# A change to a kernel

A Trainium2 kernel in raw Bass. Each change is traced through the code before it is run; then its result is given, and at the end why.

## The inputs

From the reference program:

~~~python
kernel_name = 'mk_prb_d1_jaxref_r8_855086'
_drawn_inputs = setup_inputs
def setup_inputs(seed: int=0):
    np.random.seed(seed)
    _w = jnp.asarray
    def _L0_attn_setup():
        import jax, jax.numpy as jnp
        import numpy as np
        DIM = 128
        NUM_HEADS = 16
        key = jax.random.key(seed)
        k_x, k_qw, k_qb, k_pw, k_pb = jax.random.split(key, 5)
        x = jax.random.normal(k_x, (2, 256, DIM), dtype=jnp.float32)
        s = 1.0 / np.sqrt(DIM)
        qkv_w = jax.random.uniform(k_qw, (3 * DIM, DIM), minval=-s, maxval=s, dtype=jnp.float32)
        qkv_b = jax.random.uniform(k_qb, (3 * DIM,), minval=-s, maxval=s, dtype=jnp.float32)
        proj_w = jax.random.uniform(k_pw, (DIM, DIM), minval=-s, maxval=s, dtype=jnp.float32)
        proj_b = jax.random.uniform(k_pb, (DIM,), minval=-s, maxval=s, dtype=jnp.float32)
        return {'x': x, 'qkv_w': qkv_w, 'qkv_b': qkv_b, 'proj_w': proj_w, 'proj_b': proj_b}
    _L0_attn_in = _L0_attn_setup()
    def _L0_ffn_setup():
        import jax, jax.numpy as jnp
        import numpy as np
        B, T, D, H, E, TOPK = (2, 256, 128, 512, 8, 2)
        def sq_relu(x):
            return jnp.square(jax.nn.relu(x))
        key = jax.random.key(seed)
        ks = jax.random.split(key, 6)
        s = 0.02
        return {'x': jax.random.normal(ks[0], (B, T, D), dtype=jnp.float32), 'W_router': jax.random.normal(ks[1], (D, E), dtype=jnp.float32) * s, 'W_up': jax.random.normal(ks[2], (E, D, H), dtype=jnp.float32) * s, 'W_down': jax.random.normal(ks[3], (E, H, D), dtype=jnp.float32) * s, 'W_sh_up': jax.random.normal(ks[4], (D, H), dtype=jnp.float32) * s, 'W_sh_down': jax.random.normal(ks[5], (H, D), dtype=jnp.float32) * s}
    _L0_ffn_in = _L0_ffn_setup()
    _d = {'L0_attn_x': _L0_attn_in['x'], 'L0_attn_qkv_w': _L0_attn_in['qkv_w'], 'L0_attn_qkv_b': _L0_attn_in['qkv_b'], 'L0_attn_proj_w': _L0_attn_in['proj_w'], 'L0_attn_proj_b': _L0_attn_in['proj_b'], 'L0_ffn_W_router': _L0_ffn_in['W_router'], 'L0_ffn_W_up': _L0_ffn_in['W_up'], 'L0_ffn_W_down': _L0_ffn_in['W_down'], 'L0_ffn_W_sh_up': _L0_ffn_in['W_sh_up'], 'L0_ffn_W_sh_down': _L0_ffn_in['W_sh_down']}
    _x0 = _d['L0_attn_x']
    _d['L0_attn_x'] = jax.random.normal(jax.random.fold_in(jax.random.key(seed), 1), (16, 256, 128), dtype=_x0.dtype)
    del _x0
    return _d
def setup_inputs(seed=0):
    import zlib
    import numpy as np
    out = dict(_drawn_inputs(seed))
    spreads = {}
    factors = {'L0_ffn_W_router': 3.229, 'L0_ffn_W_up': 3.105, 'L0_ffn_W_down': 2.84}
    for name, (base, spread) in spreads.items():
        noise = np.random.default_rng([zlib.crc32(name.encode()), seed]).standard_normal(out[name].shape)
        drawn = base * np.exp(spread * noise) if base else spread * noise
        out[name] = jnp.asarray(drawn.astype(out[name].dtype))
    for name, factor in factors.items():
        out[name] = (out[name] * factor).astype(out[name].dtype)
    return out
~~~

## The kernel

This version passes the check below. Parts that the changes do not touch are left out, as marked.

~~~python
from contextlib import ExitStack
import concourse.bass as bass
from concourse import mybir
F32 = mybir.dt.float32
F32R = mybir.dt.float32r
I32 = mybir.dt.int32
ALU = mybir.AluOpType
ACT = mybir.ActivationFunctionType
AX_X = mybir.AxisListType.X
P = 128
B, T, D = 16, 256, 128
NH, HD = 16, 8
GROUPS, LANES = 4, 4
TT = T // P
TILES = B * TT
E, H = 8, 512
HC = H // P
FFNS = E + 1
SCALE = HD ** -0.5
EPS = 1e-5
SLOTS = 8
VW = HD + 1
CHUNK = 4
CHUNKS = TILES // CHUNK
PART = [8, 16, 24]
QLO, KLO = 1, 2
NU = 16
NC = 2
NT = TILES * 2 + E
PAIRS = NT // 2
LATE = FFNS - 4
ROUTED_AT = 6
FILL = {4: ("up", 0), 8: ("up", 1), 15: ("down", 0)}
PREPARE = {(-2, 5): 1, (-2, 6): 2, (-2, 7): 3, (-1, 0): 4, (-1, 2): 5, (-1, 4): 6, (-1, 6): 7}
FINAL = {13: ((12, 5),), 14: ((13, 5),), 15: ((14, 5),), 16: ((15, 5),)}
def build(nc, x, wqkvT, bqkv, wprojT, bproj, w_router, w_up, w_down, w_sup, w_sdown, slots, results, out):
    with ExitStack() as ctx:
        def sb(name, shape, dt=F32):
            return ctx.enter_context(nc.sbuf_tensor(name, shape, dt))
        def bank(name):
            return ctx.enter_context(nc.psum_tensor(name, [P, 512], F32))
        def sem(name):
            return ctx.enter_context(nc.semaphore(name))
        X = sb("X", [P, TILES, D])
# ... lines 45 to 51 left out
        wsh = sb("wsh", [P, 3 * D], F32R)
        wsl = sb("wsl", [P, 3 * D], F32R)
        Wp = sb("Wp", [P, D])
        Wr = sb("Wr", [P, E])
        ident = sb("ident", [P, P])
# ... lines 57 to 59 left out
        BVP = sb("BVP", [P, 2 * D])
# ... lines 61 to 75 left out
        G = sb("G", [P, 2, 2 * TT, D])
        xch = sb("xch", [P, 2, T], F32R)
        xcl = sb("xcl", [P, 2, T], F32R)
# ... lines 79 to 83 left out
        V = sb("V", [P, 2, TT, NH * VW + 32 - VW + 1])
        PT = sb("PT", [P, 4, 512])
        Mx = sb("Mx", [P, 2, TT, LANES, 2])
        NM = sb("NM", [8, 2, T], F32R)
        OS = sb("OS", [P, 2, 2, T])
        rs = sb("rs", [P, 2, 2 * TT * LANES])
        AN = sb("AN", [P, TT, D])
        AT = sb("AT", [P, T])
        R = sb("R", [P, 2 * T])
# ... lines 93 to 102 left out
        def table(k):
            w = TILES * E
            return Dn[:, LATE:].rearrange("p e c d -> p (e c d)")[:, k * w:k * w + w].rearrange("p (t e) -> p t e", e=E)
# ... lines 106 to 108 left out
        pbank = bank("pbank")
        wbank = bank("wbank")
# ... lines 111 to 166 left out
        s_ant = sem("s_ant")
        s_y = sem("s_y")
        s_mt = sem("s_mt")
        s_p01 = sem("s_p01")
        s_p23 = sem("s_p23")
        s_vps = sem("s_vps")
        s_e = sem("s_e")
        s_t01 = sem("s_t01")
        s_t23 = sem("s_t23")
        s_nm = sem("s_nm")
        s_os = sem("s_os")
        s_at = sem("s_at")
        s_r = sem("s_r")
        s_mx = sem("s_mx")
        s_qk01 = sem("s_qk01")
        s_qk23 = sem("s_qk23")
        s_v = sem("s_v")
        s_rs = sem("s_rs")
        s_nrm = sem("s_nrm")
# ... lines 186 to 189 left out
        s_res = sem("s_res")
# ... lines 191 to 194 left out
        s_out = sem("s_out")
        def wait(eng, s, n):
            if not (isinstance(n, int) and n <= 0):
                eng.wait_ge(s, n)
        def batches(body, eng, after=None, routed=None):
# ... lines 200 to 213 left out
        def steps(step, eng):
            for p in (-1, 0, 1):
                step(p, 0, p)
            with eng.Fori(0, (PAIRS - 4) // 4) as i:
                for c in range(2, 6):
                    step(i * 4 + c, i, c)
            for p in range(PAIRS - 2, PAIRS + 1):
                step(p, 0, p)
        def has(p):
            return not isinstance(p, int) or 0 <= p < PAIRS
        def at(b, n):
            return isinstance(b, int) and b == n
        def chunk_at(b, j):
            return PREPARE.get((b, j)) if isinstance(b, int) else None
        def finals(b):
            first = (b - (ROUTED_AT + 1)) * 2
            return FINAL[b] if isinstance(b, int) else ((first, 5), (first + 1, 6))
        block = ctx.enter_context(nc.Block())
        @block.sync
        def _(sp):
            xv = x.rearrange("b (t p) d -> p (b t) d", p=P)
            ov = out.rearrange("b (t p) d -> p (b t) d", p=P)
            def tokens(k, t0, t1):
                sp.dma_start(X[:, t0:t1, :], xv[:, t0:t1, :]).then_inc(s_x[k], 16)
# ... lines 238 to 245 left out
            tokens(4, 24, 32)
            sp.dma_start(Wp[:], wprojT).then_inc(s_w[4], 16)
            sp.dma_start(Dn[:, 0], w_sdown.rearrange("(c p) d -> p c d", p=P)).then_inc(s_dn0, 16)
            sp.wait_ge(s_qz, 1)
            def residual(b, r):
                sp.dma_start(xr[:, r, :].rearrange("p (t d) -> p t d", t=TT),
                             xv[:, bass.ds(b * TT, TT), :]).then_inc(s_xrl[r], 16)
            def spread(n, r, done):
                for q in range(LANES):
                    sp.dma_start(Qb[32 * q:32 * q + 32, r, 2 * n:2 * n + 2, q, :].bitcast(F32),
                                 Qd[32 * q:32 * q + 32, 2 * n:2 * n + 2, :].bitcast(F32)).then_inc(done, 16)
            def maxima(n, r, done):
                for q in range(LANES):
                    sp.dma_start(Qb[32 * q:32 * q + 1, r, 2 * n:2 * n + 2, q, :].bitcast(F32),
                                 NM[2 * q:2 * q + 2, n, :].bitcast(F32)).then_inc(done, 16)
            def body(b, r, F, A, N, Q, S):
                if A:
                    sp.wait_ge(s_nm, 2 * b + 2)
                    maxima(1, r, s_nmB)
                if N:
                    sp.wait_ge(s_qk23, 2 * (b + 1) + 1)
                    spread(1, 1 - r, s_qb23)
                    sp.wait_ge(s_nm, 2 * (b + 1) + 1)
                    maxima(0, 1 - r, s_nmA)
                if Q:
                    sp.wait_ge(s_qk01, 2 * (b + 2) + 1)
                    spread(0, r, s_qb01)
                if N:
                    if F:
                        sp.wait_ge(s_res, b)
                    residual(b + 1, 1 - r)
                if S:
                    for c, _ in finals(b):
                        store(c)
            def store(c):
                sp.wait_ge(s_fin, c + 1)
                sp.dma_start(ov[:, bass.ds(c * TT, TT), :], X[:, bass.ds(c * TT, TT), :]).then_inc(s_out, 16)
# ... lines 283 to 286 left out
                def load(q, slot):
                    rows_ = slots[bass.ds(q * 2 * P, 2 * P), :].rearrange("(k p) d -> p k d", p=P)
                    sp.dma_start(xs[:, 2 * slot:2 * slot + 2, :], rows_).then_inc(s_xs[slot], 16)
                def load_next(q, slot):
                    sp.wait_ge(s_xt, q + 1)
                    load(q + 4, slot)
                def store_result(q, r):
                    sp.wait_ge(s_ys, q + 1)
                    rows_ = results[bass.ds(q * 2 * P, 2 * P), :].rearrange("(k p) d -> p k d", p=P)
                    sp.dma_start(rows_, ys[:, 2 * r:2 * r + 2, :]).then_inc(s_yst[r], 16)
# ... lines 297 to 309 left out
            def after(b):
                if b == 1:
                    sp.wait_ge(s_tex, 2)
                    for e in range(LATE - 1, E):
                        sp.dma_start(Dn[:, e + 1], w_down[e].rearrange("(c p) d -> p c d", p=P)).then_inc(s_dn, 16)
# ... lines 315 to 317 left out
        def _(pool):
            nc.gpsimd.memset(ident[:], 0.0).then_inc(s_id, 1)
            pool.wait_ge(s_id, 1)
            nc.gpsimd.affine_select(out=ident[:], in_=ident[:], compare_op=ALU.not_equal, fill=1.0, base=0,
# ... lines 322 to 331 left out
            def selectors():
                nc.gpsimd.memset(sel, 1.0).then_inc(s_sel, 1)
                pool.wait_ge(s_sel, 1)
                nc.gpsimd.affine_select(out=sel[:, 0, :], in_=sel[:, 0, :], compare_op=ALU.is_gt, fill=0.0, base=0,
                                        pattern=[[1, P]], channel_multiplier=-1).then_inc(s_sel, 1)
                nc.gpsimd.iota(thr[:], pattern=[[P, TILES]], base=0, channel_multiplier=0,
                               allow_small_or_imprecise_dtypes=True).then_inc(s_sel, 1)
                nc.gpsimd.iota(tix[:], pattern=[[1, NT]], base=0, channel_multiplier=0,
                               allow_small_or_imprecise_dtypes=True).then_inc(s_sel, 1)
            def fetch(b, r):
                nc.gpsimd.tensor_copy(xch[:, r, :], xTh[:, b * T:b * T + T].bitcast(F32)).then_inc(s_xc, 1)
                nc.gpsimd.tensor_copy(xcl[:, r, :], xTl[:, b * T:b * T + T].bitcast(F32)).then_inc(s_xc, 1)
            def add_bias(b, r):
                pool.wait_ge(s_xrl[r], 16 * (b // 2 + 1))
                x2 = xr[:, r, :].rearrange("p (t d) -> p t d", t=TT)
                nc.gpsimd.tensor_tensor(x2, x2, BVP[:, D:].unsqueeze(1).to_broadcast([P, TT, D]),
                                        ALU.add).then_inc(s_xrb, 1)
            def dispatch(tiles):
                for t in tiles:
                    r, n = t // TT % 2, t // TT // 2
                    if t % TT == 0 and n:
                        pool.wait_ge(s_scat[r], 64 * n)
                    for k in range(2):
                        pool.indirect_dma_start(
                            out=slots, out_offset=bass.IndirectOffsetOnAxis(ap=pos[:, k, t:t + 1], axis=0),
                            in_=X[:, t, :], in_offset=None).then_inc(s_scat[r], 16)
            def collect(c):
                if c >= 2:
                    pool.wait_ge(s_fin, c - 1)
                for k in range(2):
                    for t in range(TT):
                        pool.indirect_dma_start(
                            out=G[:, c % 2, k * TT + t, :], out_offset=None, in_=results,
                            in_offset=bass.IndirectOffsetOnAxis(ap=pos[:, k, c * TT + t:c * TT + t + 1], axis=0),
                        ).then_inc(s_G[c % 2], 16)
            def split_upper(experts):
                for e in experts:
                    k = (e - 1) % 2
                    pool.wait_ge(s_u[k], 16 * ((e + 1) // 2))
                    nc.gpsimd.tensor_copy(Uh[:, e, :], raw[k][:]).then_inc(s_uh, 1)
                    pool.wait_ge(s_uh, e + 1)
                    nc.gpsimd.tensor_tensor(Ul[:, e, :], raw[k][:], Uh[:, e, :].bitcast(F32),
                                            ALU.subtract).then_inc(s_ul, 1)
                    if e + 2 < FFNS:
                        pool.wait_ge(s_ul, e + 1)
                        load_upper(e + 2)
            def load_upper(e):
                k = (e - 1) % 2
                pool.dma_start(raw[k][:], w_up[e - 1]).then_inc(s_u[k], 16)
# ... lines 381 to 417 left out
        def _(act):
            def high_part(c):
                act.wait_ge(s_xnT, c + 1)
                nc.scalar.activation(xTh[:, 512 * c:512 * c + 512], tbank[c % 2][:], ACT.Copy).then_inc(s_hi, 1)
            def roots(k, t0, t1):
                act.wait_ge(s_stat, k)
                nc.scalar.activation(nrm[:, 1, t0:t1], nrm[:, 0, t0:t1], ACT.Sqrt).then_inc(s_sq, 1)
# ... lines 425 to 430 left out
            def after(b):
                if b == -2:
                    act.wait_ge(s_zs, 1)
                    half = NT * P // 2
                    for k in range(2):
                        act.dma_start(slots[k * half:k * half + half].rearrange("(p t) d -> p t d", p=P),
                                      zeros[:].unsqueeze(1).to_broadcast([P, NT // 2, D])).then_inc(s_zero, 16)
                    for e in range(LATE - 1):
                        act.dma_start(Dn[:, e + 1], w_down[e].rearrange("(c p) d -> p c d", p=P)).then_inc(s_dn, 16)
# ... lines 440 to 443 left out
            def ffn(b, k):
                if k in FILL and FILL[k][0] == "up":
                    n = FILL[k][1]
                    act.wait_ge(s_up, b * NC + n + 1)
                    wait(act, s_h, b * NC + n)
                    nc.scalar.activation(R[:], fbank[:], ACT.Relu).then_inc(s_r, 1)
                    act.wait_ge(s_r, b * NC + n + 1)
                    wait(act, s_dwn, b)
                    nc.scalar.activation(hT[:, 2 * n:2 * n + 2, :].rearrange("p c m -> p (c m)"), R[:],
                                         ACT.Square).then_inc(s_h, 1)
            def partial(b, r, n, qk, produced, s_t, freed):
                act.wait_ge(produced, 2 * b + qk + 1)
                wait(act, freed[0], freed[1])
                for g in range(2):
                    ins = nc.scalar.activation(tmp[:, qk, g, :], pbank[:, g * T:g * T + T], ACT.Identity,
                                               bias=bias[:, 10 + 4 * qk + 2 * n + g:11 + 4 * qk + 2 * n + g],
                                               scale=bias[:, 8 + qk:9 + qk])
                ins.then_inc(s_t, 1)
            def keep_output(b, n):
                act.wait_ge(s_pv, b * 8 + 4 * n + 4)
                wait(act, s_tr, 2 * b + n - 1)
                nc.scalar.activation(OS[:, n], obank[:].rearrange("p (g q) -> p g q", g=2), ACT.Copy).then_inc(s_os, 1)
            def keep_maxima(b, n, loaded):
                act.wait_ge(s_mt, 2 * b + n + 1)
                wait(act, loaded, 64 * b)
                nc.scalar.activation(NM[:, n, :], wbank[0:8, 0:T], ACT.Copy).then_inc(s_nm, 1)
            def body(b, r, F, A, N, Q, S):
                for j in range(SLOTS):
                    for u in (2 * j, 2 * j + 1):
                        if A:
                            act.wait_ge(s_st, b * NU + u + 1)
                            wait(act, s_pv, b * 8 + j - 1)
                            nc.scalar.activation(PT[:, u % 4, :], tbank[u % 2][:], ACT.Exp, scale=SCALE).then_inc(s_e, 1)
                        if F and u == 2:
                            keep_output(b - 1, 1)
                        if A and u == 10:
                            keep_output(b, 0)
                    if N and j < 2:
                        partial(b + 1, 1 - r, 1, j, s_p23, s_t23, (s_qk01, 2 * (b + 1) + j + 1))
                    if Q and j in (4, 5):
                        partial(b + 2, r, 0, j - 4, s_p01, s_t01, (s_qk23, 2 * (b + 1) + j - 3))
                    if N:
                        ffn(b + 1, 2 * j)
                    if A and j == 0:
                        keep_maxima(b, 1, s_nmB)
                    if F and j == 3:
                        act.wait_ge(s_ant, b)
                        wait(act, s_y, b - 1)
                        nc.scalar.activation(AT[:], wbank[:, 0:T], ACT.Copy).then_inc(s_at, 1)
                    if N and j == 4:
                        keep_maxima(b + 1, 0, s_nmA)
                    if chunk_at(b, j):
                        high_part(chunk_at(b, j))
                    if N:
                        ffn(b + 1, 2 * j + 1)
            def step(p, i, c):
                if has(p + 1):
                    act.wait_ge(s_xt, p + 2)
                    nc.scalar.activation(xrh[:].rearrange("p k d -> p (k d)"), sbank[0][:, 0:2 * P],
                                         ACT.Copy).then_inc(s_xh, 1)
                if has(p):
                    for k in range(2):
                        act.wait_ge(s_ht, p * 2 + (k + 1))
                        nc.scalar.activation(hr[:, k].rearrange("p c m -> p (c m)"), (wbank, fbank)[k][:],
                                             ACT.Square).then_inc(s_hr, 1)
            batches(body, act, after=after, routed=lambda: steps(step, act))
        @block.vector
        def _(dve):
            chain = [0]
            def link(ins):
                chain[0] += 1
                ins.then_inc(s_dve, 1)
                dve.wait_ge(s_dve, chain[0])
            def statistics(t0, t1):
                for t in range(t0, t1):
                    nc.vector.bn_stats(st6[:, t, :], X[:, t, :]).then_inc(s_dve, 1)
                chain[0] += t1 - t0
                dve.wait_ge(s_dve, chain[0])
                for t in range(t0, t1):
                    nc.vector.bn_aggr(mv[:, t, :], st6[:, t, :]).then_inc(s_dve, 1)
                chain[0] += t1 - t0
                dve.wait_ge(s_dve, chain[0])
                nc.vector.tensor_scalar(nrm[:, 0, t0:t1], mv[:, t0:t1, 1], EPS, None, ALU.add).then_inc(s_stat, 1)
            def inverse_roots(k, t0, t1):
                dve.wait_ge(s_sq, k)
                v, y, z, w = (nrm[:, n, t0:t1] for n in range(4))
                link(nc.vector.reciprocal(z, y))
                link(nc.vector.tensor_tensor(w, z, z, ALU.mult))
                link(nc.vector.tensor_tensor(w, w, v, ALU.mult))
                link(nc.vector.tensor_scalar(w, w, -0.5, 1.5, ALU.mult, ALU.add))
                link(nc.vector.tensor_tensor(y, w, z, ALU.mult))
            def standardise(c):
                for t in range(CHUNK * c, CHUNK * c + CHUNK):
                    ins = nc.vector.tensor_scalar(X[:, t, :], X[:, t, :], mv[:, t, 0:1], nrm[:, 1, t:t + 1],
                                                  ALU.subtract, ALU.mult)
                ins.then_inc(s_xn, 1)
            def low_part(c):
                dve.wait_ge(s_hi, c + 1)
                cols = slice(512 * c, 512 * c + 512)
                nc.vector.tensor_tensor(xTl[:, cols], tbank[c % 2][:], xTh[:, cols].bitcast(F32),
                                        ALU.subtract).then_inc(s_lo, 1)
            def prepare(c):
                standardise(c)
                if c >= 2:
                    low_part(c - 1)
# ... lines 549 to 583 left out
            for qk in range(2):
                nc.vector.tensor_scalar(bias[:, 10 + 4 * qk:14 + 4 * qk], bias[:, 4 * qk:4 * qk + 4],
                                        bias[:, 8 + qk:9 + qk], None, ALU.mult)
            nc.vector.tensor_copy(BVP[:], wbank[:, 128:384]).then_inc(s_bias, 1)
            inverse_roots(2, 2 * CHUNK, TILES)
            dve.wait_ge(s_uh, 1)
# ... lines 590 to 592 left out
            def bc(ap):
                return ap.unsqueeze(2).to_broadcast([P, TILES, E])
            ends = cnt[:, 3, :]
            def choose(j):
                p, work, rest = table(0), table(3), table(4)
                wt = wte[:].unsqueeze(1).to_broadcast([P, TILES, E])
                def best(k, src):
                    link(nc.vector.tensor_reduce(rm[:, k, :], src, AX_X, ALU.max))
                    link(nc.vector.tensor_tensor(work, src, bc(rm[:, k, :]), ALU.is_equal))
                    link(nc.vector.tensor_tensor(work, work, wt, ALU.mult))
                def first(k):
                    link(nc.vector.tensor_reduce(rm[:, 2, :], work, AX_X, ALU.max))
                    link(nc.vector.tensor_tensor(table(1 + k), work, bc(rm[:, 2, :]), ALU.is_equal))
                if j == 0:
                    for e in range(E):
                        nc.vector.memset(wte[:, e:e + 1], float(E - e))
                    dve.wait_ge(s_sig, 1)
                    link(nc.vector.tensor_scalar(p, p, 1.0, None, ALU.add))
                if j == 1:
                    link(nc.vector.reciprocal(p, p))
                if j == 2:
                    best(0, p)
                if j == 3:
                    first(0)
                if j == 4:
                    link(nc.vector.tensor_scalar(rest, table(1), -2.0, None, ALU.mult))
                    link(nc.vector.tensor_tensor(rest, rest, p, ALU.add))
                if j == 5:
                    best(1, rest)
                if j == 6:
                    first(1)
                    nc.vector.tensor_tensor(table(5), table(1), table(2), ALU.add).then_inc(s_M, 1)
                if j == 7:
                    link(nc.vector.tensor_tensor(rm[:, 2, :], rm[:, 0, :], rm[:, 1, :], ALU.add))
                    link(nc.vector.tensor_scalar(rm[:, 2, :], rm[:, 2, :], 1e-6, None, ALU.add))
                    link(nc.vector.reciprocal(rm[:, 3, :], rm[:, 2, :]))
                    for k in range(2):
                        link(nc.vector.tensor_tensor(rm[:, k, :], rm[:, k, :], rm[:, 3, :], ALU.mult))
            def place(j):
                before, total, spot = table(6), table(7), table(0)
                turns = [total, table(3), table(4)]
                half = TILES * E
                def sums(k):
                    a, o = turns[0 if k == 1 else 1 + k % 2], turns[2 - k % 2]
                    step = 1 << (k - 1)
                    nc.vector.tensor_copy(o[:, 0:step], a[:, 0:step])
                    link(nc.vector.tensor_tensor(o[:, step:], a[:, step:], a[:, 0:TILES - step], ALU.add))
                levels = TILES.bit_length() - 1
                upto = turns[2 - levels % 2]
                if j == 0:
                    dve.wait_ge(s_cnt, 1)
                    nc.vector.memset(cnt[:, 4, :], 0.0)
                    nc.vector.tensor_copy(before.rearrange("p t e -> p (t e)"), fbank[:, 0:half]).then_inc(s_cntr, 1)
                    nc.vector.tensor_copy(total.rearrange("p t e -> p (t e)"), fbank[:, half:2 * half]).then_inc(s_cntr, 1)
                    dve.wait_ge(s_cntr, 2)
                if j == 1:
                    for k in range(1, 1 + levels):
                        sums(k)
                if j == 2:
                    cmp = spot.rearrange("p t e -> p (t e)").rearrange("p (e t) -> p e t", e=E)
                    link(nc.vector.tensor_tensor(cmp, upto[:, TILES - 1, :].unsqueeze(2).to_broadcast([P, E, TILES]),
                                                 thr[:].unsqueeze(1).to_broadcast([P, E, TILES]), ALU.is_gt))
                    link(nc.vector.tensor_reduce(cnt[:, 0, :], cmp, AX_X, ALU.add))
                    for c in range(3):
                        step = 1 << c
                        nc.vector.tensor_copy(cnt[:, c + 1, 0:step], cnt[:, c, 0:step])
                        link(nc.vector.tensor_tensor(cnt[:, c + 1, step:], cnt[:, c, step:], cnt[:, c, 0:E - step], ALU.add))
                    link(nc.vector.tensor_scalar(cnt[:, 4, 1:E], ends[:, 0:E - 1], float(P), None, ALU.mult))
                if j == 3:
                    link(nc.vector.tensor_tensor(spot[:, 1:], before[:, 1:], upto[:, 0:TILES - 1], ALU.add))
                    link(nc.vector.tensor_copy(spot[:, 0:1], before[:, 0:1]))
                    link(nc.vector.tensor_tensor(spot, spot, cnt[:, 4, :].unsqueeze(1).to_broadcast([P, TILES, E]), ALU.add))
                if j in (3, 4):
                    k = j - 3
                    link(nc.vector.tensor_tensor(before, spot, table(1 + k), ALU.mult))
                    link(nc.vector.tensor_reduce(rm[:, 2, :], before, AX_X, ALU.add))
                    nc.vector.tensor_copy(pos[:, k, :], rm[:, 2, :]).then_inc(s_pos, 1)
                    dve.wait_ge(s_pos, k + 1)
                if j == 7:
                    nc.vector.memset(tex[:], 0.0).then_inc(s_tex, 1)
                    dve.wait_ge(s_tex, 1)
                    for e in range(E - 1):
                        link(nc.vector.scalar_tensor_tensor(out=tex[:], in0=tix[:], scalar=ends[0:1, e:e + 1],
                                                            in1=tex[:], op0=ALU.is_ge, op1=ALU.add))
                    nc.vector.tensor_scalar(texi[:], tex[:], 1.0, float(H), ALU.add, ALU.mult).then_inc(s_tex, 1)
            def ffn(b, k, q):
                if k not in FILL:
                    return
                if FILL[k][0] == "down":
                    dve.wait_ge(s_dwn, b + 1)
                    dve.wait_ge(s_xrb, b + 1)
                    y = xr[:, q, :]
                    nc.vector.tensor_tensor(y, fbank[:, 0:T], y, ALU.add).then_inc(s_cmb, 1)
            def split(b, r, n, qk, s_t, done):
                dve.wait_ge(s_t, 2 * b + qk + 1)
                if qk == 0:
                    wait(dve, (s_qb01, s_qb23)[n], 64 * b)
                for g in range(2):
                    dst = Qd[:, 2 * n + g, :] if qk == 0 else Kd[:, r, 2 * n + g, :]
                    ins = nc.vector.scalar_tensor_tensor(
                        out=dst, in0=pbank[:, g * T:g * T + T], scalar=bias[:, 4 * qk + 2 * n + g:4 * qk + 2 * n + g + 1],
                        in1=tmp[:, qk, g, :].bitcast(F32), op0=ALU.add, op1=ALU.subtract)
                ins.then_inc(done, 1)
            def normalise(b, n):
                dve.wait_ge(s_tr, 2 * b + n + 1)
                wait(dve, s_ant, b)
                m = wbank[:].rearrange("p (q h c) -> p q h c", q=TT, c=32)
                nc.vector.reciprocal(rs[:, n, :].rearrange("p (q h c) -> p q h c", q=TT, c=1), m[:, :, :, 8:9]).then_inc(s_rs, 1)
                dve.wait_ge(s_rs, 2 * b + n + 1)
                nc.vector.tensor_tensor(
                    AN[:, :, 64 * n:64 * n + 64].rearrange("p q (h d) -> p q h d", d=HD), m[:, :, :, 0:8],
                    rs[:, n, :].rearrange("p (q h) -> p q h", q=TT).unsqueeze(3).to_broadcast([P, TT, 8, HD]),
                    ALU.mult).then_inc(s_nrm, 1)
            def body(b, r, F, A, N, Q, S):
                for j in range(SLOTS):
                    if chunk_at(b, j):
                        prepare(chunk_at(b, j))
                    if at(b, 0):
                        choose(j)
                    if at(b, 1):
                        place(j)
                    for h in (2 * j, 2 * j + 1):
                        if N:
                            dve.wait_ge(s_s, (b + 1) * NU + h + 1)
                            wait(dve, s_mt, 2 * b + 1 + h // 8)
                            nc.vector.tensor_reduce(Mx[:, h // 8, :, h % 4, (h // 4) % 2],
                                                    sbank[h % 2][:].rearrange("p (q k) -> p q k", q=TT), AX_X, ALU.max,
                                                    negate=True).then_inc(s_mx, 1)
                        if h == 2 * j and N and j in (1, 2):
                            split(b + 1, 1 - r, 1, j - 1, s_t23, s_qk23)
                        if h == 2 * j and Q and j in (5, 6):
                            split(b + 2, r, 0, j - 5, s_t01, s_qk01)
                    if N and j == 3:
                        dve.wait_ge(s_vps, b + 2)
                        nc.vector.tensor_tensor(
                            V[:, 1 - r, :, 0:NH * VW].rearrange("p t (h c) -> p t h c", c=VW)[:, :, :, 0:HD],
                            pbank[:, 0:2 * D].rearrange("p (t h d) -> p t h d", t=TT, d=HD),
                            BVP[:, 0:D].rearrange("p (h d) -> p h d", d=HD).unsqueeze(1).to_broadcast([P, TT, NH, HD]),
                            ALU.add).then_inc(s_v, 1)
                    if N:
                        ffn(b + 1, 2 * j, 1 - r)
                    if F and j == 2:
                        normalise(b - 1, 1)
                    if F and j == 5:
                        dve.wait_ge(s_y, b)
                        dve.wait_ge(s_cmb, b)
                        dve.wait_ge(s_scat[1 - r], (b - 1 - (1 - r)) * 32 + 64)
                        nc.vector.tensor_tensor(Xf[:, bass.ds((b - 1) * TT * D, TT * D)], wbank[:, 0:T],
                                                xr[:, 1 - r, :], ALU.add).then_inc(s_res, 1)
                    if A and j == 6:
                        normalise(b, 0)
                    if S:
                        for c, place_ in finals(b):
                            if place_ == j:
                                finish(c, c % 2 if isinstance(c, int) else j - 5)
                    if N:
                        ffn(b + 1, 2 * j + 1, 1 - r)
            def finish(c, q):
                dve.wait_ge(s_res, c + 1)
                dve.wait_ge(s_G[q], (c // 2 + 1) * 64 if isinstance(c, int) else (c - (0, 1)[q]) * 32 + 64)
                for k in range(2):
                    for t in range(TT):
# ... lines 755 to 763 left out
            def after(b):
                if b == -1:
                    low_part(CHUNKS - 1)
            def step(p, i, c):
# ... lines 768 to 776 left out
                if has(p - 1):
                    r = (c - 1) % 2
                    dve.wait_ge(s_yd, p)
                    wait(dve, s_yst[r], i * 32 + (c - 1) // 2 * 16)
                    nc.vector.tensor_copy(ys[:, 2 * r:2 * r + 2, :].rearrange("p k d -> p (k d)"),
                                          pbank[:, 0:2 * D]).then_inc(s_ys, 1)
            batches(body, dve, after=after, routed=lambda: steps(step, dve))
        @block.tensor
        def _(pe):
            def three(o, lh, ll, rh, rl):
                nc.tensor.matmul(o, lh, rl, start=True, stop=False)
                nc.tensor.matmul(o, ll, rh, start=False, stop=False)
                return nc.tensor.matmul(o, lh, rh, start=False, stop=True)
            def transposed(c):
                pe.wait_ge(s_xn, c + 1)
                wait(pe, s_lo, c - 1)
                for t in range(CHUNK):
                    ins = nc.tensor.transpose(tbank[c % 2][:, t * P:t * P + P], X[:, CHUNK * c + t, :], ident[:])
                ins.then_inc(s_xnT, 1)
            def route(c):
                pe.wait_ge(s_lo, c + 1)
                for t in range(CHUNK * c, CHUNK * c + CHUNK):
                    cols = slice(t * P, t * P + P)
                    ins = three(obank[:, t * E:t * E + E], xTh[:, cols], xTl[:, cols], Wrh[:], Wrl[:])
                ins.then_inc(s_lg, 1)
# ... lines 802 to 811 left out
            nc.tensor.matmul(wbank[:, 128:384], rows[0:1, 1792:1920], rows[0:1, 256:512],
                             start=True, stop=True).then_inc(s_bps, 1)
            pe.wait_ge(s_wr, 1)
            def count():
                pe.wait_ge(s_M, 1)
                pe.wait_ge(s_sel, 4)
                pe.wait_ge(s_cmb, 2)
                for k in range(2):
                    ins = nc.tensor.matmul(fbank[:, k * TILES * E:(k + 1) * TILES * E], sel[:, k, :],
                                           table(5).rearrange("p t e -> p (t e)"), start=True, stop=True)
                ins.then_inc(s_cnt, 1)
            def ffn(b, k, q):
                if k not in FILL:
                    return
                kind, n = FILL[k]
                if kind == "up":
                    wait(pe, s_r, b * NC + n)
                    if n == 0:
                        wait(pe, s_cmb, b)
                        if isinstance(b, int) and b == 2:
                            pe.wait_ge(s_cntr, 2)
                    for c in range(2):
                        w = slice((2 * n + c) * P, (2 * n + c + 1) * P)
                        ins = three(fbank[:, c * T:c * T + T], Uh[:, 0, w], Ul[:, 0, w], xch[:, q, :], xcl[:, q, :])
                    ins.then_inc(s_up, 1)
                else:
                    pe.wait_ge(s_h, b * NC + 2)
                    for t in range(TT):
                        for c in range(HC):
                            ins = nc.tensor.matmul(fbank[:, t * D:t * D + D], hT[:, c, t * P:t * P + P],
                                                   Dn[:, 0, c, :], start=c == 0, stop=c == HC - 1)
                    ins.then_inc(s_dwn, 1)
            def project(b, r, n, qk, done):
                wait(pe, s_xc, 2 * (b + 1))
                for g in range(2):
                    w = 2 * n + g
                    ins = three(pbank[:, g * T:g * T + T], Wqh[:, qk, w, :], Wql[:, qk, w, :], xch[:, r, :], xcl[:, r, :])
                ins.then_inc(done, 1)
            def turn(b, n):
                pe.wait_ge(s_os, 2 * b + n + 1)
                for t in range(TT):
                    for g in range(2):
                        ins = nc.tensor.transpose(wbank[:, (2 * t + g) * P:(2 * t + g) * P + P],
                                                  OS[:, n, g, t * P:t * P + P], ident[:])
                ins.then_inc(s_tr, 1)
            def turn_max(b, n):
                pe.wait_ge(s_mx, b * NU + 8 * n + 8)
                for t in range(TT):
                    ins = nc.tensor.transpose(wbank[0:8, t * P:t * P + P],
                                              Mx[:, n, t].rearrange("p q g -> p (q g)"), ident[:])
                ins.then_inc(s_mt, 1)
            def values(b, j, r):
                g, kt = j // 2, j % 2
                pe.wait_ge(s_e, b * NU + 2 * j + 2)
                if j == 0:
                    pe.wait_ge(s_v, b + 1)
                    wait(pe, s_os, 2 * b)
                if j == 4:
                    pe.wait_ge(s_os, 2 * b + 1)
                for q in range(LANES):
                    ins = nc.tensor.matmul(obank[32 * q:32 * q + 32, (g % 2) * T:(g % 2) * T + T],
                                           V[:, r, kt, (4 * g + q) * VW:(4 * g + q) * VW + 32],
                                           PT[:, (2 * j + q // 2) % 4, (q % 2) * T:(q % 2) * T + T],
                                           start=kt == 0, stop=kt == 1)
                ins.then_inc(s_pv, 1)
            def body(b, r, F, A, N, Q, S):
                for j in range(SLOTS):
                    if at(b, -1) and j == 0:
                        pe.wait_ge(s_qz, 1)
                        pe.wait_ge(s_vz, 5)
                        pe.wait_ge(s_w[4], 16)
                        pe.wait_ge(s_ul, 1)
                        pe.wait_ge(s_dn0, 16)
                    if at(b, 0) and j == 1:
                        pe.wait_ge(s_sig, 1)
                    if A:
                        if j == 0:
                            pe.wait_ge(s_nmA, 64 * (b + 1))
                        if j == 4:
                            pe.wait_ge(s_nmB, 64 * (b + 1))
                        for u in (2 * j, 2 * j + 1):
                            g, kt, half = u // 4, (u // 2) % 2, u % 2
                            wait(pe, s_e, b * NU + u - 1)
                            nc.tensor.matmul(tbank[u % 2][:], Kd[:, r, g, kt * P:kt * P + P],
                                             Qb[:, r, g, 2 * half:2 * half + 2, :], start=True, stop=True).then_inc(s_st, 1)
                    for h in (2 * j, 2 * j + 1):
                        if N:
                            g, q = h // 4, h % 4
                            if h == 0:
                                pe.wait_ge(s_qk01, 2 * (b + 1) + 2)
                                pe.wait_ge(s_qb01, 64 * (b + 2))
                            if h == 8:
                                pe.wait_ge(s_qk23, 2 * (b + 1) + 2)
                                pe.wait_ge(s_qb23, 64 * (b + 2))
                            wait(pe, s_mx, (b + 1) * NU + h - 1)
                            for t in range(TT):
                                ins = nc.tensor.matmul(sbank[h % 2][:, t * T:t * T + T],
                                                       Qb[:, 1 - r, g, q, t * P:t * P + P], Kd[:, 1 - r, g, :],
                                                       start=True, stop=True)
                            ins.then_inc(s_s, 1)
                        if N and h % 2 == 0:
                            ffn(b + 1, h, 1 - r)
                    if N and j == 0:
                        wait(pe, s_qk01, 2 * (b + 1) + 2)
                        project(b + 1, 1 - r, 1, 0, s_p23)
                    if N and j == 1:
                        pe.wait_ge(s_qk23, 2 * (b + 1) + 1)
                        project(b + 1, 1 - r, 1, 1, s_p23)
                    if N and j == 2:
                        pe.wait_ge(s_qk23, 2 * (b + 1) + 2)
                        for t in range(TT):
                            ins = three(pbank[:, t * D:t * D + D], xch[:, 1 - r, t * P:t * P + P],
                                        xcl[:, 1 - r, t * P:t * P + P], wsh[:, 2 * D:], wsl[:, 2 * D:])
                        ins.then_inc(s_vps, 1)
                    if Q and j == 4:
                        if N:
                            pe.wait_ge(s_v, b + 2)
                        project(b + 2, r, 0, 0, s_p01)
                    if Q and j == 5:
                        pe.wait_ge(s_qk01, 2 * (b + 2) + 1)
                        project(b + 2, r, 0, 1, s_p01)
                    if A and j == 0:
                        pe.wait_ge(s_nm, 2 * b + 1)
                        wait(pe, s_nrm, 2 * b - 1)
                        turn_max(b, 1)
                    if F and j == 2:
                        if A:
                            pe.wait_ge(s_nm, 2 * b + 2)
                        else:
                            pe.wait_ge(s_nrm, 2 * b - 1)
                        turn(b - 1, 1)
                    if F and j == 3:
                        pe.wait_ge(s_nrm, 2 * b)
                        for t in range(TT):
                            ins = nc.tensor.transpose(wbank[:, t * P:t * P + P], AN[:, t, :], ident[:])
                        ins.then_inc(s_ant, 1)
                    if N and j == 4:
                        if F:
                            pe.wait_ge(s_at, b)
                        elif A:
                            pe.wait_ge(s_nm, 2 * b + 2)
                        turn_max(b + 1, 0)
                    if F and j == 5:
                        pe.wait_ge(s_at, b)
                        if N:
                            pe.wait_ge(s_nm, 2 * b + 3)
                        for t in range(TT):
                            ins = nc.tensor.matmul(wbank[:, t * D:t * D + D], AT[:, t * P:t * P + P], Wp[:],
                                                   start=True, stop=True)
                        ins.then_inc(s_y, 1)
                    if A and j == 6:
                        if F:
                            pe.wait_ge(s_res, b)
                        elif N:
                            pe.wait_ge(s_nm, 2 * b + 3)
                        turn(b, 0)
                    if chunk_at(b, j):
                        transposed(chunk_at(b, j))
                        route(chunk_at(b, j) - 1)
                    if j == 0 and F:
                        values(b - 1, 7, 1 - r)
                    if j and A:
                        values(b, j - 1, r)
                    if N:
                        ffn(b + 1, 2 * j + 1, 1 - r)
            experts = [[pe.alloc_register(f"expert{r}{k}") for k in range(2)] for r in range(2)]
            Uhf, Ulf = (w[:].rearrange("p e h -> p (e h)") for w in (Uh, Ul))
            Dnf = Dn[:].rearrange("p e c d -> p (e c d)")
            def step(p, i, c):
                now, last = experts[c % 2], experts[(c - 1) % 2]
                def start(reg):
                    return pe.snap(reg, min_val=H, max_val=E * H)
                if has(p):
                    pe.wait_ge(s_xl, p + 1)
                    wait(pe, s_rr, p * 2)
                    for k in range(2):
                        cols = bass.ds(start(now[k]), H)
                        three(tbank[k][:], xrh[:, k, :], xrl[:, k, :], Uhf[:, cols], Ulf[:, cols]).then_inc(s_hu, 1)
                if has(p + 1):
                    pe.wait_ge(s_xs[(c + 1) % 4], i * 16 + ((c + 1) // 4 + 1) * 16)
# ... lines 992 to 994 left out
                if has(p - 1):
                    wait(pe, s_ys, p - 1)
                    for k in range(2):
                        pe.wait_ge(s_hr, p * 2 + (k - 1))
# ... lines 999 to 1012 left out
            def routed():
                pe.wait_ge(s_mx, (ROUTED_AT + 2) * NU)
                pe.wait_ge(s_e, (ROUTED_AT + 1) * NU)
                pe.wait_ge(s_qk01, 2 * (ROUTED_AT + 2) + 2)
                pe.wait_ge(s_nrm, 2 * ROUTED_AT + 1)
                pe.wait_ge(s_r, (ROUTED_AT + 2) * NC)
                pe.wait_ge(s_cmb, ROUTED_AT + 2)
                pe.wait_ge(s_tex, 2)
                pe.wait_ge(s_ul, FFNS)
                pe.wait_ge(s_dn, 16 * E)
                steps(step, pe)
                pe.wait_ge(s_ys, PAIRS)
            def after(b):
                if b == -1:
                    route(CHUNKS - 1)
                    pe.wait_ge(s_bias, 1)
                if b == 0:
                    count()
            batches(body, pe, after=after, routed=routed)
def kernel(L0_attn_x, L0_attn_qkv_w, L0_attn_qkv_b, L0_attn_proj_w, L0_attn_proj_b, L0_ffn_W_router,
# ... lines 1033 to 1044 left out
    args = [nc.dram_tensor(n, a.shape, F32, kind="ExternalInput").ap() for n, a in arrays.items()]
    out = nc.dram_tensor("out_0", (B, T, D), F32, kind="ExternalOutput").ap()
    slots = nc.dram_tensor("slots", (NT * P, D), F32, kind="Internal").ap()
    results = nc.dram_tensor("results", (NT * P, D), F32, kind="Internal").ap()
# ... lines 1049 to 1051 left out
~~~

## The check

Each version is built for the chip and then run in the instruction-level simulator with its race detector on. The run must end, and the outputs must be finite and agree with the reference within bounds. A version can fail by a data race, a semaphore race, a deadlock, NaN or inf, wrong values, a read of memory that it has not written, or a refusal by the build. The simulator fills memory that was never written with NaN and refuses most reads of bytes that still belong to an earlier tile. The race detector takes semaphore waits and drains, with what follows from them, as order. Queue order serves between TensorE's matmuls and transposes, except in the row-tile case below; on another engine it does not order a compute instruction's write after an earlier compute instruction's read, whatever the distance. It also counts as data races, when nothing orders them, two engines on one PSUM bank and 32-partition quadrant, reads included; two matmuls from different row tiles of one tiling mode into one bank and quadrant; and two Pool instructions in which different Q7 cores both read or both write the same 16 partitions, the cores being counted from each operand's start partition. A wait on an engine's compute instruction covers its earlier compute instructions. Most reads of SBUF or PSUM bytes last written under another tensor's name are refused, padding included.

## Change 1, to the kernel above

~~~diff
--- before.py
+++ after.py
@@ -478,10 +478,11 @@
                             keep_output(b - 1, 1)
                         if A and u == 10:
                             keep_output(b, 0)
-                    if N and j < 2:
-                        partial(b + 1, 1 - r, 1, j, s_p23, s_t23, (s_qk01, 2 * (b + 1) + j + 1))
-                    if Q and j in (4, 5):
-                        partial(b + 2, r, 0, j - 4, s_p01, s_t01, (s_qk23, 2 * (b + 1) + j - 3))
+                    qk = j // 2 % 2
+                    if N and j in (0, 2):
+                        partial(b + 1, 1 - r, 1, qk, s_p23, s_t23, (s_qk01, 2 * (b + 1) + qk + 1))
+                    if Q and j in (4, 6):
+                        partial(b + 2, r, 0, qk, s_p01, s_t01, (s_qk23, 2 * (b + 1) + qk + 1))
                     if N:
                         ffn(b + 1, 2 * j)
                     if A and j == 0:
@@ -711,6 +712,13 @@
                         choose(j)
                     if at(b, 1):
                         place(j)
+                    if N and j == 4:
+                        dve.wait_ge(s_vps, b + 2)
+                        nc.vector.tensor_tensor(
+                            V[:, 1 - r, :, 0:NH * VW].rearrange("p t (h c) -> p t h c", c=VW)[:, :, :, 0:HD],
+                            pbank[:, 0:2 * D].rearrange("p (t h d) -> p t h d", t=TT, d=HD),
+                            BVP[:, 0:D].rearrange("p (h d) -> p h d", d=HD).unsqueeze(1).to_broadcast([P, TT, NH, HD]),
+                            ALU.add).then_inc(s_v, 1)
                     for h in (2 * j, 2 * j + 1):
                         if N:
                             dve.wait_ge(s_s, (b + 1) * NU + h + 1)
@@ -718,17 +726,10 @@
                             nc.vector.tensor_reduce(Mx[:, h // 8, :, h % 4, (h // 4) % 2],
                                                     sbank[h % 2][:].rearrange("p (q k) -> p q k", q=TT), AX_X, ALU.max,
                                                     negate=True).then_inc(s_mx, 1)
-                        if h == 2 * j and N and j in (1, 2):
-                            split(b + 1, 1 - r, 1, j - 1, s_t23, s_qk23)
-                        if h == 2 * j and Q and j in (5, 6):
-                            split(b + 2, r, 0, j - 5, s_t01, s_qk01)
-                    if N and j == 3:
-                        dve.wait_ge(s_vps, b + 2)
-                        nc.vector.tensor_tensor(
-                            V[:, 1 - r, :, 0:NH * VW].rearrange("p t (h c) -> p t h c", c=VW)[:, :, :, 0:HD],
-                            pbank[:, 0:2 * D].rearrange("p (t h d) -> p t h d", t=TT, d=HD),
-                            BVP[:, 0:D].rearrange("p (h d) -> p h d", d=HD).unsqueeze(1).to_broadcast([P, TT, NH, HD]),
-                            ALU.add).then_inc(s_v, 1)
+                        if h == 2 * j and N and j in (1, 3):
+                            split(b + 1, 1 - r, 1, j // 2, s_t23, s_qk23)
+                        if h == 2 * j and Q and j in (5, 7):
+                            split(b + 2, r, 0, j // 2 - 2, s_t01, s_qk01)
                     if N:
                         ffn(b + 1, 2 * j, 1 - r)
                     if F and j == 2:
@@ -894,6 +895,12 @@
                             wait(pe, s_e, b * NU + u - 1)
                             nc.tensor.matmul(tbank[u % 2][:], Kd[:, r, g, kt * P:kt * P + P],
                                              Qb[:, r, g, 2 * half:2 * half + 2, :], start=True, stop=True).then_inc(s_st, 1)
+                    if N and j == 4:
+                        pe.wait_ge(s_qk23, 2 * (b + 1) + 2)
+                        for t in range(TT):
+                            ins = three(pbank[:, t * D:t * D + D], xch[:, 1 - r, t * P:t * P + P],
+                                        xcl[:, 1 - r, t * P:t * P + P], wsh[:, 2 * D:], wsl[:, 2 * D:])
+                        ins.then_inc(s_vps, 1)
                     for h in (2 * j, 2 * j + 1):
                         if N:
                             g, q = h // 4, h % 4
@@ -914,57 +921,16 @@
                     if N and j == 0:
                         wait(pe, s_qk01, 2 * (b + 1) + 2)
                         project(b + 1, 1 - r, 1, 0, s_p23)
-                    if N and j == 1:
+                    if N and j == 2:
                         pe.wait_ge(s_qk23, 2 * (b + 1) + 1)
                         project(b + 1, 1 - r, 1, 1, s_p23)
-                    if N and j == 2:
-                        pe.wait_ge(s_qk23, 2 * (b + 1) + 2)
-                        for t in range(TT):
-                            ins = three(pbank[:, t * D:t * D + D], xch[:, 1 - r, t * P:t * P + P],
-                                        xcl[:, 1 - r, t * P:t * P + P], wsh[:, 2 * D:], wsl[:, 2 * D:])
-                        ins.then_inc(s_vps, 1)
                     if Q and j == 4:
                         if N:
                             pe.wait_ge(s_v, b + 2)
                         project(b + 2, r, 0, 0, s_p01)
-                    if Q and j == 5:
+                    if Q and j == 6:
                         pe.wait_ge(s_qk01, 2 * (b + 2) + 1)
                         project(b + 2, r, 0, 1, s_p01)
-                    if A and j == 0:
-                        pe.wait_ge(s_nm, 2 * b + 1)
-                        wait(pe, s_nrm, 2 * b - 1)
-                        turn_max(b, 1)
-                    if F and j == 2:
-                        if A:
-                            pe.wait_ge(s_nm, 2 * b + 2)
-                        else:
-                            pe.wait_ge(s_nrm, 2 * b - 1)
-                        turn(b - 1, 1)
-                    if F and j == 3:
-                        pe.wait_ge(s_nrm, 2 * b)
-                        for t in range(TT):
-                            ins = nc.tensor.transpose(wbank[:, t * P:t * P + P], AN[:, t, :], ident[:])
-                        ins.then_inc(s_ant, 1)
-                    if N and j == 4:
-                        if F:
-                            pe.wait_ge(s_at, b)
-                        elif A:
-                            pe.wait_ge(s_nm, 2 * b + 2)
-                        turn_max(b + 1, 0)
-                    if F and j == 5:
-                        pe.wait_ge(s_at, b)
-                        if N:
-                            pe.wait_ge(s_nm, 2 * b + 3)
-                        for t in range(TT):
-                            ins = nc.tensor.matmul(wbank[:, t * D:t * D + D], AT[:, t * P:t * P + P], Wp[:],
-                                                   start=True, stop=True)
-                        ins.then_inc(s_y, 1)
-                    if A and j == 6:
-                        if F:
-                            pe.wait_ge(s_res, b)
-                        elif N:
-                            pe.wait_ge(s_nm, 2 * b + 3)
-                        turn(b, 0)
                     if chunk_at(b, j):
                         transposed(chunk_at(b, j))
                         route(chunk_at(b, j) - 1)
~~~

### Trace

1. Hunks in order.
 - ACT `body`: `qk = j // 2 % 2`. `partial(b + 1, ..)` moves to j 0 and 2, and `partial(b + 2, ..)` to j 4 and 6. Touches `pbank`, `tmp`, `s_p23`, `s_p01`, `s_t23`, `s_t01`, `s_qk01`, `s_qk23`.
 - Vector `body`, first part: the V addition (`pbank`, `BVP`, `V`, `s_vps`, `s_v`) goes to the head of j 4, before the reductions.
 - Vector `body`, second part: `split` runs at j 1, 3 (batch b+1) and 5, 7 (batch b+2); the old V block at j 3 is deleted.
 - Tensor `body`, first part: the V matmuls move from j 2 to j 4, before the score matmuls.
 - Tensor `body`, second part: the second projections move to j 2 and j 6. Seven blocks are deleted: `turn_max(b, 1)`, `turn(b - 1, 1)`, the `AN` transposes with `s_ant`, `turn_max(b + 1, 0)`, the `Wp` matmuls with `s_y`, `turn(b, 0)`, and the old V matmuls. Touches `wbank`, `s_mt`, `s_tr`, `s_ant`, `s_y`.

2. The ACT index. At j 0, 2, 4, 6 the value `j // 2 % 2` is 0, 1, 0, 1. The old `freed` counts were `2 * (b + 1) + j + 1` for j 0, 1 and `2 * (b + 1) + j - 3` for j 4, 5, giving offsets 1, 2 and 1, 2. The new `qk + 1` gives the same. On Vector, `j // 2` at 1, 3 is 0, 1 and `j // 2 - 2` at 5, 7 is 0, 1. The numbers agree.

3. First trip, b = -2, which prepares batch 0. (`batches` is partly left out; the flags are taken as Q alone, as PREPARE and the `has`-style counts suggest.) Tensor j 4: `project(0, .., s_p01)` makes `s_p01` 1. ACT j 4 reads `pbank` and makes `s_t01` 1. Vector j 5 waits `s_t01` >= 1 and makes `s_qk01` 1. Tensor j 6 waits `s_qk01` >= 1 and makes `s_p01` 2. ACT j 6 follows, then Vector j 7 makes `s_qk01` 2. Each `pbank` overwrite waits for the Vector read, which itself waited for the ACT read, so ACT and Vector never meet there.

4. b = -1, with N and Q. Tensor j 0 waits `s_qk01` >= 2, met, and makes `s_p23` 1. ACT j 0 makes `s_t23` 1; Vector j 1 makes `s_qk23` 1. Tensor j 2 waits `s_qk23` >= 1 and makes `s_p23` 2; ACT j 2, then Vector j 3 gives `s_qk23` 2. Tensor j 4 waits `s_qk23` >= 2 and writes the V product to `pbank`, `s_vps` 1. Vector j 4 waits `b + 2` = 1 and makes `s_v` 1. Tensor then waits `s_v` >= 1 before `project(1, .., s_p01)`.

5. Does the moved Vector addition at the head of j 4 form a cycle with the score matmuls? Tensor issues the V matmuls before h = 8, and their wait `s_qk23` >= 2 needs only Vector j 3. Vector j 3 needs scores h 6, 7, issued at Tensor j 3, ahead of j 4. No cycle arises. After the addition, Vector wants `s_s` >= 9, and Tensor h = 8 needs `s_qb23` >= 64, fed by `spread(1, ..)` on sync after `s_qk23` >= 1. That is also met.

6. Does V get overwritten too early at the new place? The last reader of `V[:, 1 - r]` is `values(b - 1, 7, 1 - r)` at Tensor j 0 of body b. The V matmuls at j 4 come later on that queue; the Trainium skill's TensorE page says matmuls start and complete in program order, so `s_vps` covers the reader. Closed.

7. Now the deleted blocks. Who raises `s_mt`? The only printed increment is in `turn_max`: `ins.then_inc(s_mt, 1)`. Its printed calls were `turn_max(b, 1)` at j 0 and `turn_max(b + 1, 0)` at j 4. Both are deleted, and no added line calls it. The same holds for `turn` (`s_tr`), for `s_ant` and for `s_y`: each increment is deleted or sits in a helper without a caller.

8. Were their waits deleted too? ACT keeps `if N and j == 4: keep_maxima(b + 1, 0, s_nmA)`, whose first line is `act.wait_ge(s_mt, 2 * b + n + 1)`. In body b = -1 that is called with batch 0 and n 0: `s_mt` >= 1. `s_mt` stays 0, so ACT stops there. Other waits remain as well, among them Vector's `wait(dve, s_mt, 2 * b + 1 + h // 8)`, `dve.wait_ge(s_tr, ..)`, `dve.wait_ge(s_y, b)` and ACT's `act.wait_ge(s_ant, b)`.
 Could an unseen line feed `s_mt`? Unseen lines are unchanged, and the old count was exact at one per printed call: batch b, n 0 wants 2b + 1 and n 1 wants 2b + 2. An extra source would have broken that pairing.

9. How far do the others get? ACT at b = -1, j 4 has issued `partial(1, ..)`, making `s_t01` 3, and the `ffn(0, 8)` work, before it stops. It never reaches `high_part(6)`, which comes later in the same slot. `s_hi` therefore stays 6.
 - Vector j 4: `prepare(6)` runs `low_part(5)`, waiting `s_hi` >= 6, met. The reductions for b = -1 want `s_mt` >= -1 or 0, which `wait` skips. Vector j 5: `split(1, ..)` waits `s_t01` >= 3, met. Vector j 6: `prepare(7)` standardises and then `low_part(6)` waits `s_hi` >= 7, never met.
 - Tensor j 6: h = 13 wants `s_mx` >= 12, met by reductions 0 to 11. `project(1, .., 1)` waits `s_qk01` >= 3, met by the Vector split at j 5. Then `transposed(7)` wants `s_xn` >= 8 and `s_lo` >= 6, both met, and `route(6)` wants `s_lo` >= 7, never met.
 - Sync: `maxima(0, 1 - r, s_nmA)` follows `sp.wait_ge(s_nm, 2 * (b + 1) + 1)` = 1. `s_nm` comes only from `keep_maxima`, so sync stops.
 All of these engines wait for ever, ending at ACT's unmet `s_mt`.

10. Could a race be reported before the stall? The accesses moved in b = -2 and b = -1 are on `pbank`, `tmp`, `V` and `Qd`/`Kd`, and all are ordered by steps 3 to 6. For `tmp`, `partial(1, 0, qk 0)` at j 4 waits `s_qk23` >= 1, the Vector read of that `tmp` half. In `tbank`, `transposed(6)` waits `s_lo` >= 5, after the last reads of bank 0. `wbank` loses its attention-side Tensor writers, and its reader `keep_maxima` is held at its wait, so nothing stale is read. Before the stall each reduction writes its own elements of `Mx`, which is no longer read, and this gives no conflict.

11. Weighing. The reordering of projections and V is sound in the printed lines. The certain fault is that the seven-block deletion removes every producer of `s_mt`, `s_tr`, `s_ant` and `s_y` while the consumers stay. The first wait met on any schedule is ACT's `s_mt` >= 1 at b = -1, j 4, well before any output is stored. The forecast is a hang.

Verdict before the run: it deadlocks (chance of passing: 2 in 100).

### Result

The version deadlocked.

~~~text
DeadlockException: Deadlock detected!
simulate(): machine quiescent with 50 timeline(s) still parked — deadlock:
  core 0 I-1220: parked on SemWait { wait: SyncWait { sync_type: semaphore, id: 173, ant_name: Some("s_mt"), wait_mode: sem_ge_imm, wait_value: Some(1), wait_reg: None }, receive_overhead_ns: 8 }
  core 0 I-2731: parked on SemWait { wait: SyncWait { sync_type: semaphore, id: 131, ant_name: Some("s_hi"), wait_mode: sem_ge_imm, wait_value: Some(7), wait_reg: None }, receive_overhead_ns: 7 }
  core 0 I-4477: parked on SemWait { wait: SyncWait { sync_type: semaphore, id: 132, ant_name: Some("s_lo"), wait_mode: sem_ge_imm, wait_value: Some(7), wait_reg: None }, receive_overhead_ns: 29 }
[cut]
~~~

## Trying a fix

Steps 7 to 9 found this fault: I-1220, parked on `s_mt` >= 1, is `keep_maxima(0, 0, s_nmA)`; the waits on `s_hi` and `s_lo` >= 7 follow from it. The message is cut. The six `wbank` blocks must return in their old order.

~~~diff
--- before.py
+++ after.py
@@ -932,4 +932,39 @@
                         pe.wait_ge(s_qk01, 2 * (b + 2) + 1)
                         project(b + 2, r, 0, 1, s_p01)
+                    if A and j == 0:
+                        pe.wait_ge(s_nm, 2 * b + 1)
+                        wait(pe, s_nrm, 2 * b - 1)
+                        turn_max(b, 1)
+                    if F and j == 2:
+                        if A:
+                            pe.wait_ge(s_nm, 2 * b + 2)
+                        else:
+                            pe.wait_ge(s_nrm, 2 * b - 1)
+                        turn(b - 1, 1)
+                    if F and j == 3:
+                        pe.wait_ge(s_nrm, 2 * b)
+                        for t in range(TT):
+                            ins = nc.tensor.transpose(wbank[:, t * P:t * P + P], AN[:, t, :], ident[:])
+                        ins.then_inc(s_ant, 1)
+                    if N and j == 4:
+                        if F:
+                            pe.wait_ge(s_at, b)
+                        elif A:
+                            pe.wait_ge(s_nm, 2 * b + 2)
+                        turn_max(b + 1, 0)
+                    if F and j == 5:
+                        pe.wait_ge(s_at, b)
+                        if N:
+                            pe.wait_ge(s_nm, 2 * b + 3)
+                        for t in range(TT):
+                            ins = nc.tensor.matmul(wbank[:, t * D:t * D + D], AT[:, t * P:t * P + P], Wp[:],
+                                                   start=True, stop=True)
+                        ins.then_inc(s_y, 1)
+                    if A and j == 6:
+                        if F:
+                            pe.wait_ge(s_res, b)
+                        elif N:
+                            pe.wait_ge(s_nm, 2 * b + 3)
+                        turn(b, 0)
                     if chunk_at(b, j):
                         transposed(chunk_at(b, j))
~~~

The restored blocks raise `s_mt`, `s_tr`, `s_ant` and `s_y` with their old counts, and every `wbank` write again waits for its reader. The projections and the V product keep their new slots on `pbank`. The remaining risk is the left-out Pool body: the V matmuls now read `xch` at j 4, but they precede the last `s_up` matmuls of that batch, which likely guard the refill. A pass is expected. Chance of passing: 89 in 100.

The patched version passed the check.

The run confirms that returning the six blocks ends the stall and that the projections and the V product work in their new slots, with no chip run of the patched version. The patch cures the fault, adds no order beyond the old waits, and gives up only the deletion of those blocks. The forecast's remark on the Pool refill guessed at left-out lines; the pass agrees with it but does not show those lines.

## Why change 1 failed

The deciding rule comes from the code: a `wait_ge` whose remaining producers cannot reach the count is never met. Before the change, `turn_max`, `turn` and the `s_ant` and `s_y` blocks in Tensor's `body` gave the waits on `s_mt`, `s_tr`, `s_ant` and `s_y` their increments; the change removed all of these and kept the waits. The Trainium skill's page on debugging hangs lists unsatisfiable semaphore waits as a cause of kernel hangs, so a chip would hang too (not run).

The trace in hindsight. The forecast was right. Steps 7 and 8 decided it, matching the removed increments to the waits that stayed; step 9 predicted the parked values. Step 3 inferred the flags of body b = -2, since `batches` is partly left out, and step 8 inferred that no unseen line raises `s_mt`; the parked wait settles the second. The patched version keeps the moved projections and V addition, and its pass agrees with steps 2 to 6, which found them sound.

To carry over. When a change drops instructions, list every `then_inc` in the dropped lines and in helpers left without a caller, and look on every engine for remaining waits on those semaphores whose counts the remaining producers cannot reach.
